# A change to a kernel

A Trainium2 kernel in raw Bass. Each change is traced through the code before it is run; then its result is given, and at the end why.

## The inputs

From the reference program:

~~~python
kernel_name = 'mk_conv_preact_d1_conv_nchw256_988218'
_drawn_inputs = setup_inputs
def setup_inputs(seed: int = 0):
    np.random.seed(seed)
    _w = jnp.asarray
    def _rec_inputs():
        import jax
        import jax.numpy as jnp
        _gk = jax.random.key(seed)
        x = -0.000125 + 0.9999 * jax.random.normal(jax.random.fold_in(_gk, 1), (8, 256, 128, 128), jnp.float32)
        return x
    x = _rec_inputs()
    def _L0_conv_setup():
        import jax, jax.numpy as jnp
        import numpy as np
        B, C, H, W = (8, 256, 128, 128)
        HEADS = 16
        HEADC = C // HEADS
        EPS = 1e-05
        def _layernorm(x, w, b):
            mean = jnp.mean(x, axis=-1, keepdims=True)
            std = jnp.std(x, axis=-1, keepdims=True, ddof=1)
            return (x - mean) / (std + EPS) * w + b
        key = jax.random.key(seed)
        k1, k2 = jax.random.split(key)
        x = jax.random.normal(k1, (B, C, H, W), dtype=jnp.float32)
        w_qkv = jax.random.normal(k2, (3 * C, C), dtype=jnp.float32) * (1.0 / np.sqrt(C))
        b_qkv = jnp.zeros((3 * C,), dtype=jnp.float32)
        kln_w = jnp.ones((HEADS, HEADC), dtype=jnp.float32)
        kln_b = jnp.zeros((HEADS, HEADC), dtype=jnp.float32)
        vln_w = jnp.ones((HEADS, HEADC), dtype=jnp.float32)
        vln_b = jnp.zeros((HEADS, HEADC), dtype=jnp.float32)
        return {'x': x, 'w_qkv': w_qkv, 'b_qkv': b_qkv, 'kln_w': kln_w, 'kln_b': kln_b, 'vln_w': vln_w, 'vln_b': vln_b}
    _L0_conv_all = _L0_conv_setup()
    _L0_conv_in = {k: v for k, v in _L0_conv_all.items() if k in ('w_qkv', 'b_qkv', 'kln_w', 'kln_b', 'vln_w', 'vln_b', )}
    del _L0_conv_all
    return {
        "x": x,
        "L0_conv_w_qkv": _L0_conv_in["w_qkv"],
        "L0_conv_b_qkv": _L0_conv_in["b_qkv"],
        "L0_conv_kln_w": _L0_conv_in["kln_w"],
        "L0_conv_kln_b": _L0_conv_in["kln_b"],
        "L0_conv_vln_w": _L0_conv_in["vln_w"],
        "L0_conv_vln_b": _L0_conv_in["vln_b"],
    }
def setup_inputs(seed=0):
    import zlib
    import numpy as np
    out = dict(_drawn_inputs(seed))
    spreads = {'L0_conv_b_qkv': (0.0, 0.1),
     'L0_conv_kln_w': (1.0, 0.2),
     'L0_conv_kln_b': (0.0, 0.1),
     'L0_conv_vln_w': (1.0, 0.2),
     'L0_conv_vln_b': (0.0, 0.1)}
    factors = {}
    for name, (base, spread) in spreads.items():
        noise = np.random.default_rng([zlib.crc32(name.encode()), seed]).standard_normal(out[name].shape)
        drawn = base * np.exp(spread * noise) if base else spread * noise
        out[name] = jnp.asarray(drawn.astype(out[name].dtype))
    for name, factor in factors.items():
        out[name] = (out[name] * factor).astype(out[name].dtype)
    return out
~~~

## The kernel

This version passes the check below. Parts that the changes do not touch are left out, as marked.

~~~python
from contextlib import ExitStack
import concourse.bass as bass
from concourse import mybir
B, C, H, W = 8, 256, 128, 128
N = H * W
HEADS, D = 16, 16
J = D - 1
P = 128
HALVES = C // P
NG = 32
GROUP = C // NG
PAIR = 2 * 3 * D
PAIRS = HEADS // 2
GN_EPS, LN_EPS = 1e-5, 1e-5
KV = 2 * HEADS * J
TILE = 128
GT = 2
STEP = TILE * GT
UNIT = 2 * STEP
SLOT = 2 * UNIT
ISTEPS = N // STEP
IUNITS = N // UNIT
STEPS = B * ISTEPS
PACK = 32
LAG = 5
SHIFT = ISTEPS + LAG
ACC = 3
RING = 72
FREE = 8
KVS = 3
XAS = 3
XSS = 3
OUTS = 3
STATS_OVER = 53
AGGR = STATS_OVER
MEAN = AGGR + 3
FOLD = 10
Y_SCALE = 64.0
W_SCALE = 1024.0
M_SCALE = 2048.0
TINY = 1e-30
C_MASK, C_AVG, C_KEPT = 0, 128, 256
C_HEL, C_QG, C_EG, C_QL, C_EL = 256, 316, 348, 380, 508
C_WIDTH = 636
fp32 = mybir.dt.float32
fp16 = mybir.dt.float16
ALU = mybir.AluOpType
ACT = mybir.ActivationFunctionType
AX = mybir.AxisListType
RMAX = bass.bass_isa.ReduceOp.max
def build(nc, x, w_qkv, b_qkv, kln_w, kln_b, vln_w, vln_b, consts, out):
# ... lines 52 to 54 left out
    with ctx:
        def sb(name, shape, dt):
            return ctx.enter_context(nc.sbuf_tensor(name, shape, dt))
        def sem(name):
            return ctx.enter_context(nc.semaphore(name))
        ring = sb("ring", [P, RING, 2, HALVES, STEP], fp16)
# ... lines 61 to 63 left out
        kv = sb("kv", [P, KVS, GT, 2 * HEADS, D], fp32)
# ... lines 65 to 68 left out
        w_hi = sb("w_hi", [P, HALVES, KV], fp16)
        w_lo = sb("w_lo", [P, HALVES, KV], fp16)
        bias = sb("bias", [P, KV], fp32)
# ... lines 72 to 74 left out
        g_mat = sb("g_mat", [P, 2, C + 1], fp32)
        l_mat = sb("l_mat", [P, 2, P], fp32)
# ... lines 77 to 86 left out
        gn_eps = sb("gn_eps", [P, 1], fp32)
        gl_max = sb("gl_max", [P, 4], fp32)
        gl_scale = sb("gl_scale", [P, 4], fp32)
        gl_inv = sb("gl_inv", [P, 4], fp32)
        row_scale = sb("row_scale", [P, 2], fp32)
        gmean = sb("gmean", [P, 2, HALVES], fp32)
        x_scale = sb("x_scale", [P, 2, HALVES], fp32)
        y_scale = sb("y_scale", [P, 2, HALVES], fp32)
# ... lines 95 to 101 left out
        words = ring[:, :, :, :, :].rearrange("p s l a t -> p (s l a t)").bitcast(fp32)
        room = words[:, 0:FREE * 2 * STEP]
        at = [0]
        def setup_room(rows, width):
            at[0] += width
            assert at[0] <= FREE * 2 * STEP
            return room[0:rows, at[0] - width:at[0]]
        tab2 = setup_room(P, C_WIDTH - C_KEPT)
        wt = setup_room(PAIR, PAIRS * (C + 1)).rearrange("p (t n) -> p t n", t=PAIRS)
        ones = setup_room(1, P)
        brow = setup_room(1, KV)
        klw = setup_room(PAIR, PAIRS)
        klb = setup_room(PAIR, PAIRS)
        lk = setup_room(PAIR, PAIRS * 32).rearrange("p (t n) -> p t n", t=PAIRS)
        vlw = setup_room(P, C)
        vlb = setup_room(P, C)
        wmax = setup_room(P, 3 * 32).rearrange("p (a n) -> p a n", a=3)
        amax = setup_room(P, 32)
        alpha = setup_room(P, 32)
        w0 = C_WIDTH - C_KEPT
        ws = room[:, w0:w0 + KV]
        prod = ctx.enter_context(nc.psum_tensor("prod", [P, 4, 512], fp32))
        blend = ctx.enter_context(nc.psum_tensor("blend", [P, 2, 512], fp32))
        acc = ctx.enter_context(nc.psum_tensor("acc", [P, 512], fp32))
        small = ctx.enter_context(nc.psum_tensor("small", [P, 512], fp32))
        hel = tab2[0:PAIR, C_HEL - C_KEPT:C_HEL - C_KEPT + 60].rearrange("p (v x) -> p v x", v=2)
        avg = tab[:, C_AVG:C_AVG + P]
        mask = tab[:, C_MASK:C_MASK + P]
        consts_in = sem("consts_in")
        setup_cleared = sem("setup_cleared")
        setup_ident = sem("setup_ident")
        setup_w = sem("setup_w")
        setup_g = sem("setup_g")
        setup_lk = sem("setup_lk")
        setup_amax = sem("setup_amax")
        setup_wmax = sem("setup_wmax")
        setup_brow = sem("setup_brow")
        setup_rows = sem("setup_rows")
        setup_scale = sem("setup_scale")
        setup_done = sem("setup_done")
        act_setup = sem("act_setup")
        first_in = [sem(f"first_in{i}") for i in range(N // SLOT)]
        xa_in = [sem(f"xa_in{i}") for i in range(XAS)]
        xs_in = [sem(f"xs_in{i}") for i in range(XSS)]
        stored = [sem(f"stored{i}") for i in range(OUTS)]
        stats_done = sem("stats_done")
        chan_ready = sem("chan_ready")
        group_sum = sem("group_sum")
        std_ready = sem("std_ready")
        scale_ready = sem("scale_ready")
        normed = sem("normed")
        hi_ready = sem("hi_ready")
        split_ready = sem("split_ready")
# ... lines 155 to 178 left out
        def first_slot(i):
            at = (FREE + 4 * i) * 2 * STEP
            return words[:, at:at + HALVES * SLOT].rearrange("p (a t) -> p a t", a=HALVES)
        def unit_x(v):
            if v < IUNITS:
                return first_slot(v // 2)[:, :, (v % 2) * UNIT:(v % 2 + 1) * UNIT]
            return xa[:, v % XAS, :, :]
        def step_x(s):
            return unit_x(s // 2)[:, :, (s % 2) * STEP:(s % 2 + 1) * STEP]
        def y_hi(s):
            return ring[:, s % RING, 0, :, :]
        def y_lo(s):
            return ring[:, s % RING, 1, :, :]
        def loads_of(v):
            return v // XAS - (IUNITS + (v - IUNITS) % XAS) // XAS + 1
        def chunks(j):
            n = 2 * IUNITS
            return range(n * min(j, STATS_OVER) // STATS_OVER, n * min(j + 1, STATS_OVER) // STATS_OVER)
        @block.sync
        def _(sp):
            for i in range(N // SLOT):
                sp.dma_start(first_slot(i), x_v[0, :, :, i * SLOT:(i + 1) * SLOT]).then_inc(first_in[i], 16)
            def load_unit(v):
                if v - XAS >= IUNITS:
                    sp.wait_ge(split_ready, 2 * (v - XAS) + 2)
                b, u = v // IUNITS, v % IUNITS
                sp.dma_start(xa[:, v % XAS, :, :], x_v[b, :, :, u * UNIT:(u + 1) * UNIT])\
                  .then_inc(xa_in[v % XAS], 16)
            def load_chunk(b, c):
                n = (b - 1) * 2 * IUNITS + c
                if n >= XSS:
                    sp.wait_ge(stats_done, 2 * IUNITS + n - XSS + 1)
                sp.dma_start(xs[:, n % XSS, :], x_v[b, :, c % 2, c // 2 * UNIT:(c // 2 + 1) * UNIT])\
                  .then_inc(xs_in[n % XSS], 16)
            def store(k):
                b, u, half = k // ISTEPS, k % ISTEPS // 2, k % 2
                sp.wait_ge(evacuated, k + 1)
                sp.dma_start(out_v[b, :, half, u * UNIT:(u + 1) * UNIT], o_sb[:, k % OUTS, :])\
                  .then_inc(stored[k % OUTS], 16)
            sp.wait_ge(setup_done, 1)
            for c in range(XSS):
                load_chunk(1, c)
            for s in range(STEPS + SHIFT):
                v = (s + 6) // 2
                if s % 2 == 0 and IUNITS <= v < B * IUNITS:
                    load_unit(v)
                b, j = (s + 2) // ISTEPS, (s + 2) % ISTEPS
                if b + 1 < B:
                    for c in chunks(j):
                        if b > 0 or c >= XSS:
                            load_chunk(b + 1, c)
                if s >= SHIFT:
                    store(s - SHIFT)
            for i in range(OUTS):
                sp.wait_ge(stored[i], 16 * len(range(i, STEPS, OUTS)))
        @block.gpsimd
        def _(pool):
            nc.gpsimd.memset(klw, 0.0)
            nc.gpsimd.memset(klb, 0.0).then_inc(setup_cleared, 1)
            nc.gpsimd.memset(ident[:, :], 1.0).then_inc(setup_cleared, 1)
            pool.wait_ge(setup_cleared, 2)
            nc.gpsimd.affine_select(ident[:, :], ident[:, :], [[-1, P]], ALU.is_equal, 0.0, base=0,
                                    channel_multiplier=1).then_inc(setup_ident, 1)
            pool.wait_ge(setup_wmax, 1)
            nc.gpsimd.partition_all_reduce(amax, wmax[:, 0, :], P, RMAX).then_inc(setup_amax, 1)
            def low(s):
                pool.wait_ge(hi_ready, s + 1)
                nc.gpsimd.tensor_tensor(y_lo(s), step_x(s), y_hi(s), ALU.subtract).then_inc(split_ready, 1)
            def sigmas(s):
                pool.wait_ge(sigma_ready, s + 1)
                i = s % KVS
                nc.gpsimd.tensor_tensor(kv[:, i, :, :, J], sigma[:, i, :, :],
                                        eps_h[:, None, :].to_broadcast([P, GT, 2 * HEADS]),
                                        ALU.add).then_inc(pool_sig, 1)
                pool.wait_ge(pool_sig, s + 1)
                nc.gpsimd.tensor_tensor(sig_kv[:, i, :, :], kv[:, i, :, 0:HEADS, J],
                                        kv[:, i, :, HEADS:, J], ALU.mult).then_inc(sig_kv_ready, 1)
            def scale_v(s):
                pool.wait_ge(inv_ready, s + 1)
                i = s % KVS
                v = kv[:, i, :, HEADS:, :]
                nc.gpsimd.tensor_tensor(v, v, inv_kv[:, i, :, :, None].to_broadcast([P, GT, HEADS, D]),
                                        ALU.mult).then_inc(v_scaled, 1)
            low(0)
            low(1)
            for w in range(STEPS + 1):
                if w >= 1:
                    sigmas(w - 1)
                if w + 2 < STEPS:
                    low(w + 2)
                if w >= 1:
                    scale_v(w - 1)
        @block.scalar
        def _(act):
            act.dma_start(tab[:, :], consts[:, 0:C_KEPT]).then_inc(consts_in, 16)
            act.dma_start(tab2, consts[:, C_KEPT:]).then_inc(consts_in, 16)
            with nc.allow_non_contiguous_dma(reason="small parameters"):
                act.dma_start(wt[:, :, 0:C], w_qkv.rearrange("(t p) c -> p t c", p=PAIR)).then_inc(consts_in, 16)
                act.dma_start(wt[:, :, C:C + 1], b_qkv.rearrange("(t p one) -> p t one", p=PAIR, one=1)).then_inc(consts_in, 16)
                act.dma_start(vlw, vln_w.rearrange("(one h) d -> one (h d)", one=1).to_broadcast([P, C])).then_inc(consts_in, 16)
                act.dma_start(vlb, vln_b.rearrange("(one h) d -> one (h d)", one=1).to_broadcast([P, C])).then_inc(consts_in, 16)
                act.wait_ge(setup_cleared, 1)
                for row in range(2):
                    q0 = row * 3 * D
                    act.dma_start(klw[q0:q0 + D, :], kln_w.rearrange("(t r) d -> r d t", r=2)[row]).then_inc(consts_in, 16)
                    act.dma_start(klb[q0:q0 + D, :], kln_b.rearrange("(t r) d -> r d t", r=2)[row]).then_inc(consts_in, 16)
            act.wait_ge(setup_g, 1)
            nc.scalar.activation(g_mat[:, 0, :], blend[:, 0, 0:C + 1], ACT.Copy).then_inc(act_setup, 1)
            nc.scalar.activation(g_mat[:, 1, :], blend[:, 1, 0:C + 1], ACT.Copy).then_inc(act_setup, 1)
            def group_std(b):
                act.wait_ge(group_sum, 2 * b + 2)
                nc.scalar.activation(x_scale[:, b % 2, :], small[:, 0:HALVES], ACT.Sqrt,
                                     scale=1.0 / Y_SCALE ** 2, bias=gn_eps[:, 0:1]).then_inc(std_ready, 1)
            def normalise(v, a):
                b = v // IUNITS
                if v % IUNITS == 0 and a == 0:
                    act.wait_ge(scale_ready, b + 1)
                if v >= IUNITS:
                    act.wait_ge(xa_in[v % XAS], 16 * loads_of(v))
                t = unit_x(v)[:, a, :]
                nc.scalar.activation(t, t, ACT.Identity, scale=y_scale[:, b % 2, a:a + 1],
                                     bias=y_shift[:, b % 2, a:a + 1]).then_inc(normed, 1)
            def high(s):
                act.wait_ge(normed, 2 * (s // 2) + 2)
                if FREE <= s < RING:
                    act.wait_ge(split_ready, s - FREE + 4)
                if s >= RING:
                    act.wait_ge(mixed, (s - RING) // 2 * 2 + 2)
                nc.scalar.activation(y_hi(s), step_x(s), ACT.Copy).then_inc(hi_ready, 1)
            def squares(s):
                act.wait_ge(biased, s + 1)
                if s >= 1:
                    act.wait_ge(summed, s)
                nc.scalar.activation(sq[:, :].rearrange("p (t h j) -> p t h j", t=GT, j=J),
                                     kv[:, s % KVS, :, :, 0:J], ACT.Square).then_inc(squared, 1)
            def roots(s):
                act.wait_ge(summed, s + 1)
                t = sigma[:, s % KVS, :, :]
                nc.scalar.activation(t, t, ACT.Sqrt, scale=1.0 / (D - 1)).then_inc(sigma_ready, 1)
            def evacuate(k):
                b, half = k // ISTEPS, k % 2
                if k % ISTEPS == 0:
                    act.wait_ge(shift_ready, b + 1)
                if k >= OUTS:
                    act.wait_ge(stored[k % OUTS], 16 * (k // OUTS))
                act.wait_ge(mixed, k + 1)
                nc.scalar.activation(o_sb[:, k % OUTS, :], blend[:, half, :], ACT.Identity,
                                     scale=out_scale[:, b % 2, half:half + 1],
                                     bias=shift[:, b % 2, half:half + 1]).then_inc(evacuated, 1)
            def copy_u(b):
                act.wait_ge(u_prod, b + 1)
                nc.scalar.activation(u_mat[:, :, 0:C], small[:, :].rearrange("p (g c) -> p g c", g=2),
                                     ACT.Copy).then_inc(u_ready, 1)
                nc.scalar.activation(u_mat[:, :, C:C + 1], acc[:, 2 * P:2 * P + 2].rearrange("p (g c) -> p g c", g=2),
                                     ACT.Copy).then_inc(u_ready, 1)
            group_std(0)
            normalise(0, 0)
            normalise(0, 1)
            high(0)
            high(1)
            normalise(1, 0)
            normalise(1, 1)
            high(2)
            normalise(2, 0)
            for w in range(STEPS + SHIFT - 1):
                b, j = w // ISTEPS, w % ISTEPS
                v, a = ((w + 5) // 2, 0) if w % 2 else ((w + 4) // 2, 1)
                if v < B * IUNITS:
                    normalise(v, a)
                if w < STEPS:
                    squares(w)
# ... lines 350 to 360 left out
        def _(dve):
            count = [0]
            def own(ins):
                count[0] += 1
                ins.then_inc(dve_step, 1)
                dve.wait_ge(dve_step, count[0])
            def first_stats(slots):
                for i in slots:
                    dve.wait_ge(first_in[i], 16)
                    for half in range(HALVES):
                        for h in range(SLOT // UNIT):
                            dve.bn_stats(stats[:, half, 2 * i + h, :],
                                         first_slot(i)[:, half, h * UNIT:(h + 1) * UNIT]).then_inc(stats_done, 1)
            dve.memset(ones, 1.0)
            dve.memset(acc[:, :], 0.0)
            dve.wait_ge(consts_in, 16 * 10)
            qg = tab2[0:PAIR, C_QG - C_KEPT:C_QG - C_KEPT + 32]
            eg = tab2[0:PAIR, C_EG - C_KEPT:C_EG - C_KEPT + 32]
            for t in range(PAIRS):
                own(dve.tensor_scalar(lk[:, t, :], qg, klw[:, t:t + 1], None, ALU.mult))
            for t in range(PAIRS):
                ins = dve.scalar_tensor_tensor(lk[:, t, :], eg, klb[:, t:t + 1], lk[:, t, :], ALU.mult, ALU.add)
            ins.then_inc(setup_lk, 1)
            for g in range(2):
                w_g, b_g = vlw[:, g * P:(g + 1) * P], vlb[:, g * P:(g + 1) * P]
                own(dve.tensor_tensor(l_mat[:, g, :], tab2[:, C_QL - C_KEPT:C_QL - C_KEPT + P], w_g, ALU.mult))
                own(dve.tensor_tensor(b_g, tab2[:, C_EL - C_KEPT:C_EL - C_KEPT + P], b_g, ALU.mult))
                own(dve.tensor_tensor(l_mat[:, g, :], l_mat[:, g, :], b_g, ALU.add))
            first_stats(range(0, 3))
            dve.wait_ge(setup_w, 1)
            dve.tensor_copy(brow, prod[0:1, 2, 0:KV]).then_inc(setup_brow, 1)
            first_stats(range(3, 4))
            dve.wait_ge(setup_w, 2)
            for i, bank in enumerate((0, 1, 3)):
                own(dve.tensor_reduce(wmax[:, i, :], prod[:, bank, 0:KV].rearrange("p (h j) -> p h j", j=J),
                                      AX.X, ALU.max, apply_absolute_value=True))
            own(dve.tensor_tensor(wmax[:, 0, :], wmax[:, 0, :], wmax[:, 1, :], ALU.max))
            dve.tensor_tensor(wmax[:, 0, :], wmax[:, 0, :], wmax[:, 2, :], ALU.max).then_inc(setup_wmax, 1)
            dve.wait_ge(act_setup, 2)
            own(dve.tensor_reduce(gl_max[:, 0:2], g_mat[:, :, 0:C], AX.X, ALU.max, apply_absolute_value=True))
            dve.tensor_reduce(gl_max[:, 2:4], l_mat[:, :, :], AX.X, ALU.max, apply_absolute_value=True).then_inc(setup_rows, 1)
            first_stats(range(4, 6))
            dve.wait_ge(setup_scale, 1)
            own(dve.tensor_scalar(gl_scale[:, :], small[:, 0:4], float(N), TINY, ALU.mult, ALU.max))
            own(dve.reciprocal(gl_inv[:, :], gl_scale[:, :]))
            for g in range(2):
                own(dve.tensor_scalar(g_mat[:, g, :], g_mat[:, g, :], gl_inv[:, g:g + 1], None, ALU.mult))
                own(dve.tensor_scalar(l_mat[:, g, :], l_mat[:, g, :], gl_inv[:, 2 + g:3 + g], None, ALU.mult))
            own(dve.tensor_tensor(row_scale[:, :], gl_scale[:, 0:2], gl_scale[:, 2:4], ALU.mult))
            dve.wait_ge(setup_amax, 1)
            own(dve.tensor_scalar(amax, amax, TINY, None, ALU.max))
            own(dve.reciprocal(alpha, amax))
            own(dve.tensor_scalar(eps_h[:, :], alpha, LN_EPS * W_SCALE * Y_SCALE, None, ALU.mult))
            own(dve.tensor_scalar(alpha, alpha, W_SCALE, None, ALU.mult))
            heads = alpha[:, :, None].to_broadcast([P, 2 * HEADS, J])
            for a in range(HALVES):
                own(dve.tensor_tensor(ws.rearrange("p (h j) -> p h j", j=J),
                                      prod[:, a, 0:KV].rearrange("p (h j) -> p h j", j=J), heads, ALU.mult))
                own(dve.tensor_copy(w_hi[:, a, :], ws))
                own(dve.tensor_tensor(w_lo[:, a, :], ws, w_hi[:, a, :], ALU.subtract))
            own(dve.tensor_tensor(ws.rearrange("p (h j) -> p h j", j=J),
                                  prod[:, 3, 0:KV].rearrange("p (h j) -> p h j", j=J), heads, ALU.mult))
            own(dve.tensor_scalar(bias[:, :], ws, Y_SCALE, None, ALU.mult))
            dve.memset(gn_eps[:, :], GN_EPS / Y_SCALE ** 2).then_inc(setup_done, 1)
            def chunk_stats(b, c):
                n = (b - 1) * 2 * IUNITS + c
                dve.wait_ge(xs_in[n % XSS], 16 * (n // XSS + 1))
                dve.bn_stats(stats[:, c % 2, c // 2, :], xs[:, n % XSS, :]).then_inc(stats_done, 1)
            def channel_stats(b, a):
                if a == 0:
                    dve.wait_ge(stats_done, 2 * IUNITS * (b + 1))
                ins = dve.bn_aggr(chan[:, a, :], stats[:, a, :, :])
                if a == HALVES - 1:
                    ins.then_inc(chan_ready, 1)
            def group_mean(b):
                dve.wait_ge(group_sum, 2 * b + 1)
                own(dve.tensor_copy(gmean[:, b % 2, :], small[:, 0:HALVES]))
                own(dve.tensor_tensor(dev[:, :], chan[:, :, 0], gmean[:, b % 2, :], ALU.subtract))
                own(dve.tensor_tensor(dev2[:, :], dev[:, :], dev[:, :], ALU.mult))
                dve.tensor_tensor(dev[:, :], dev2[:, :], chan[:, :, 1], ALU.add).then_inc(chan_ready, 1)
            def group_scale(b):
                i = b % 2
                dve.wait_ge(std_ready, b + 1)
                own(dve.reciprocal(y_scale[:, i, :], x_scale[:, i, :]))
                dve.scalar_tensor_tensor(y_shift[:, i, :], gmean[:, i, :], -1.0, y_scale[:, i, :],
                                         ALU.mult, ALU.mult).then_inc(scale_ready, 1)
            def fold_rows(b):
                i = b % 2
# ... lines 449 to 458 left out
                dve.tensor_scalar(s_mat[:, 0, :], ident[:, :], f_row[:, 0:1], None, ALU.mult)
                dve.tensor_scalar(s_mat[:, 1, :], ident[:, :], f_row[:, 1:2], None, ALU.mult).then_inc(fold_ready, 1)
            def fold(b):
                dve.wait_ge(fold_prod, b + 1)
                dve.tensor_tensor(l_sc[:, :, :], l_mat[:, :, :],
                                  small[:, 0:2 * P].rearrange("p (g c) -> p g c", g=2), ALU.mult)
                dve.tensor_scalar(d_mat[:, 0, :], ident[:, :], d_row[:, 0:1], None, ALU.mult)
                dve.tensor_scalar(d_mat[:, 1, :], ident[:, :], d_row[:, 1:2], None, ALU.mult).then_inc(folded, 1)
            def add_bias(s):
                if s >= KVS:
                    dve.wait_ge(kv_done, s - KVS + 1)
                dve.wait_ge(projected, s + 1)
                dve.tensor_tensor(
                    kv[:, s % KVS, :, :, 0:J],
                    prod[:, 2 * (s % 2):2 * (s % 2) + 2, 0:KV].rearrange("p t (h j) -> p t h j", j=J),
                    bias[:, :].rearrange("p (h j) -> p h j", j=J)[:, None, :, :].to_broadcast([P, GT, 2 * HEADS, J]),
                    ALU.add).then_inc(biased, 1)
            def sum_squares(s):
                dve.wait_ge(squared, s + 1)
                dve.tensor_reduce(sigma[:, s % KVS, :, :],
                                  sq[:, :].rearrange("p (t h j) -> p t h j", t=GT, j=J),
                                  AX.X, ALU.add).then_inc(summed, 1)
            def invert(s):
                dve.wait_ge(sig_kv_ready, s + 1)
                dve.reciprocal(inv_kv[:, s % KVS, :, :], sig_kv[:, s % KVS, :, :]).then_inc(inv_ready, 1)
            def read_sums(b):
                dve.wait_ge(kv_done, ISTEPS * (b + 1))
                dve.tensor_tensor(s_mat[:, :, :], acc[:, 0:2 * P].rearrange("p (g c) -> p g c", g=2),
                                  mask[:, None, :].to_broadcast([P, 2, P]), ALU.mult).then_inc(s_ready, 1)
            def split_m(b):
                dve.wait_ge(m_prod, b + 1)
                hi = m_hi[:, b % 2, :, :, :].rearrange("p g a c -> p (g a c)")
                lo = m_lo[:, b % 2, :, :, :].rearrange("p g a c -> p (g a c)")
                own(dve.tensor_scalar(hi, small[:, :], M_SCALE, None, ALU.mult))
                dve.scalar_tensor_tensor(lo, small[:, :], M_SCALE, hi, ALU.mult, ALU.subtract).then_inc(m_ready, 1)
            def out_shift(b):
                i = b % 2
                dve.wait_ge(shift_prod, b + 1)
                own(dve.tensor_tensor(shift[:, i, :], small[:, 0:HALVES], total[:, i, :], ALU.mult))
                dve.tensor_tensor(shift[:, i, :], shift[:, i, :], gmean[:, i, :], ALU.add).then_inc(shift_ready, 1)
            first_stats(range(6, N // SLOT))
            for a in range(HALVES):
                channel_stats(0, a)
            group_mean(0)
            group_scale(0)
            for w in range(STEPS + 4):
                b, j = w // ISTEPS, w % ISTEPS
                if w < STEPS:
                    add_bias(w)
                if 1 <= w <= STEPS:
                    invert(w - 1)
                if j == 1 and b >= 1:
# ... lines 511 to 531 left out
        def _(pe):
            pe.wait_ge(consts_in, 16 * 10)
            pe.wait_ge(setup_lk, 1)
            for t in range(PAIRS):
                for a in range(HALVES):
                    o = prod[:, a, 0:KV].rearrange("p (v x) -> p v x", v=2)[:, :, 30 * t:30 * t + 30]
                    pe.matmul(o, wt[:, t, a * P:(a + 1) * P], hel, start=True, stop=True)
                o = prod[0:1, 2, 0:KV].rearrange("p (v x) -> p v x", v=2)[:, :, 30 * t:30 * t + 30]
                ins = pe.matmul(o, wt[:, t, C:C + 1], hel, start=True, stop=True)
            ins.then_inc(setup_w, 1)
            for t in range(PAIRS):
                r = 32 * (t % 4)
                ins = pe.matmul(blend[r:r + 32, t // 4, 0:C + 1], lk[:, t, :], wt[:, t, :], start=True, stop=True)
            ins.then_inc(setup_g, 1)
            pe.wait_ge(setup_brow, 1)
            pe.matmul(prod[:, 3, 0:KV], ones, brow, start=True, stop=True).then_inc(setup_w, 1)
            pe.wait_ge(setup_rows, 1)
            pe.matmul(small[:, 0:4], mask, gl_max[:, :], start=True, stop=True).then_inc(setup_scale, 1)
            pe.wait_ge(setup_ident, 1)
            pe.wait_ge(setup_done, 1)
            def mean_over_group(b):
                pe.wait_ge(chan_ready, 2 * b + 1)
                pe.matmul(small[:, 0:HALVES], avg, chan[:, :, 0], start=True, stop=True).then_inc(group_sum, 1)
            def square_over_group(b):
                pe.wait_ge(chan_ready, 2 * b + 2)
                pe.matmul(small[:, 0:HALVES], avg, dev[:, :], start=True, stop=True).then_inc(group_sum, 1)
            def project(s, t):
                if t == 0:
                    pe.wait_ge(split_ready, s + 1)
                    if s >= 2:
                        pe.wait_ge(biased, s - 1)
                o = prod[:, 2 * (s % 2) + t, 0:KV]
                tok = slice(t * TILE, (t + 1) * TILE)
                for a in range(HALVES):
                    hi, lo = y_hi(s)[:, a, tok], y_lo(s)[:, a, tok]
                    pe.matmul(o, hi, w_hi[:, a, :], start=a == 0, stop=False)
                    pe.matmul(o, hi, w_lo[:, a, :], start=False, stop=False)
                    ins = pe.matmul(o, lo, w_hi[:, a, :], start=False, stop=a == HALVES - 1)
                if t == GT - 1:
                    ins.then_inc(projected, 1)
            def accumulate(s):
                pe.wait_ge(v_scaled, s + 1)
# ... lines 574 to 577 left out
                for t in range(GT):
                    for g in range(2):
                        for r in range(0, P, PACK):
                            h = 8 * g + r // D
                            ins = pe.matmul(acc[r:r + PACK, g * P + r:g * P + r + PACK],
# ... lines 583 to 586 left out
                                            skip_group_check=True)
                ins.then_inc(kv_done, 1)
            def mix(k):
                b, u, half = k // ISTEPS, k // 2, k % 2
# ... lines 591 to 595 left out
                for a in range(HALVES):
# ... lines 597 to 599 left out
                    ins = pe.matmul(blend[:, half, :], m_lo[:, b % 2, half, a, :], hi, start=False,
                                    stop=a == HALVES - 1)
                ins.then_inc(mixed, 1)
            def spread_rows(b):
                pe.wait_ge(fold_ready, b + 1)
                for g in range(2):
                    ins = pe.matmul(small[:, g * P:(g + 1) * P], mask, s_mat[:, g, :], start=True, stop=True)
                ins.then_inc(fold_prod, 1)
            def multiply_u(b):
                pe.wait_ge(s_ready, b + 1)
                for g in range(2):
                    pe.matmul(small[:, g * C:(g + 1) * C], s_mat[:, g, :], g_mat[:, g, 0:C], start=True, stop=True)
                for g in range(2):
                    ins = pe.matmul(acc[:, 2 * P + g:2 * P + g + 1], s_mat[:, g, :], g_mat[:, g, C:C + 1],
                                    start=True, stop=True, skip_group_check=True)
                ins.then_inc(u_prod, 1)
            def multiply_m(b):
                pe.wait_ge(u_ready, 2 * (b + 1))
                pe.wait_ge(folded, b + 1)
                for g in range(2):
                    for a in range(HALVES):
                        o = small[:, g * C + a * P:g * C + (a + 1) * P]
                        ins = pe.matmul(o, u_mat[:, g, a * P:(a + 1) * P], l_sc[:, g, :], start=True, stop=a != g)
                        if a == g:
                            ins = pe.matmul(o, ident[:, :], d_mat[:, g, :], start=False, stop=True)
                ins.then_inc(m_prod, 1)
            def multiply_shift(b):
                pe.wait_ge(m_ready, b + 1)
                for g in range(2):
                    ins = pe.matmul(small[:, g:g + 1], l_sc[:, g, :], u_mat[:, g, C:C + 1], start=True, stop=True)
                ins.then_inc(shift_prod, 1)
            mean_over_group(0)
            square_over_group(0)
            for s in range(STEPS + SHIFT):
                b, j = s // ISTEPS, s % ISTEPS
                if s >= SHIFT:
                    mix(s - SHIFT)
                if b + 1 < B and j == MEAN:
                    mean_over_group(b + 1)
                if b + 1 < B and j == MEAN + 1:
# ... lines 640 to 675 left out
_INS = ["x", "L0_conv_w_qkv", "L0_conv_b_qkv", "L0_conv_kln_w", "L0_conv_kln_b", "L0_conv_vln_w", "L0_conv_vln_b"]
def kernel(**inputs):
# ... lines 678 to 683 left out
    for name in _INS:
        a = _np.ascontiguousarray(inputs[name])
        arrays[f"in_{name}"] = a
        args.append(nc.dram_tensor(f"in_{name}", a.shape, _mybir.dt.from_np(a.dtype), kind="ExternalInput").ap())
    tables = _tables()
    arrays["in_tables"] = tables
    args.append(nc.dram_tensor("in_tables", tables.shape, fp32, kind="ExternalInput").ap())
    args.append(nc.dram_tensor("out_0", (B, C, H, W), fp32, kind="ExternalOutput").ap())
# ... lines 692 to 695 left out
~~~

## The check

Each version is built for the chip and then run in the instruction-level simulator with its race detector on. The run must end, and the outputs must be finite and agree with the reference within bounds. A version can fail by a data race, a semaphore race, a deadlock, NaN or inf, wrong values, a read of memory that it has not written, or a refusal by the build. The simulator fills memory that was never written with NaN and refuses most reads of bytes that still belong to an earlier tile. The race detector takes semaphore waits and drains, with what follows from them, as order. Queue order serves between TensorE's matmuls and transposes, except in the row-tile case below; on another engine it does not order a compute instruction's write after an earlier compute instruction's read, whatever the distance. It also counts as data races, when nothing orders them, two engines on one PSUM bank and 32-partition quadrant, reads included; two matmuls from different row tiles of one tiling mode into one bank and quadrant; and two Pool instructions in which different Q7 cores both read or both write the same 16 partitions, the cores being counted from each operand's start partition. A wait on an engine's compute instruction covers its earlier compute instructions. Most reads of SBUF or PSUM bytes last written under another tensor's name are refused, padding included.

## Change 1, to the kernel above

~~~diff
--- before.py
+++ after.py
@@ -119,7 +119,10 @@
         amax = setup_room(P, 32)
         alpha = setup_room(P, 32)
         w0 = C_WIDTH - C_KEPT
-        ws = room[:, w0:w0 + KV]
+        ws = room[:, w0:w0 + 3 * KV].rearrange("p (i n) -> p i n", i=3)
+        lk2 = kv[0:PAIR, 0, :, :, :].rearrange("p a h j -> p (a h j)")[:, 0:PAIRS * 32]\
+            .rearrange("p (t n) -> p t n", t=PAIRS)
+        l_mat2 = kv[:, 1, :, :, :].rearrange("p a h j -> p (a h j)")[:, 0:2 * P].rearrange("p (g c) -> p g c", g=2)
         prod = ctx.enter_context(nc.psum_tensor("prod", [P, 4, 512], fp32))
         blend = ctx.enter_context(nc.psum_tensor("blend", [P, 2, 512], fp32))
         acc = ctx.enter_context(nc.psum_tensor("acc", [P, 512], fp32))
@@ -130,6 +133,17 @@
         consts_in = sem("consts_in")
         setup_cleared = sem("setup_cleared")
         setup_ident = sem("setup_ident")
+        setup_lkw = sem("setup_lkw")
+        setup_lkb = sem("setup_lkb")
+        setup_lw = sem("setup_lw")
+        setup_lb = sem("setup_lb")
+        setup_l = sem("setup_l")
+        setup_copied = sem("setup_copied")
+        setup_alpha = sem("setup_alpha")
+        setup_ws = sem("setup_ws")
+        setup_hi = sem("setup_hi")
+        setup_lo = sem("setup_lo")
+        setup_inv = sem("setup_inv")
         setup_w = sem("setup_w")
         setup_g = sem("setup_g")
         setup_lk = sem("setup_lk")
@@ -138,7 +152,6 @@
         setup_brow = sem("setup_brow")
         setup_rows = sem("setup_rows")
         setup_scale = sem("setup_scale")
-        setup_done = sem("setup_done")
         act_setup = sem("act_setup")
         first_in = [sem(f"first_in{i}") for i in range(N // SLOT)]
         xa_in = [sem(f"xa_in{i}") for i in range(XAS)]
@@ -197,6 +210,8 @@
         @block.sync
         def _(sp):
             for i in range(N // SLOT):
+                if i == 1:
+                    sp.wait_ge(consts_in, 16 * 10)
                 sp.dma_start(first_slot(i), x_v[0, :, :, i * SLOT:(i + 1) * SLOT]).then_inc(first_in[i], 16)
             def load_unit(v):
                 if v - XAS >= IUNITS:
@@ -215,7 +230,6 @@
                 sp.wait_ge(evacuated, k + 1)
                 sp.dma_start(out_v[b, :, half, u * UNIT:(u + 1) * UNIT], o_sb[:, k % OUTS, :])\
                   .then_inc(stored[k % OUTS], 16)
-            sp.wait_ge(setup_done, 1)
             for c in range(XSS):
                 load_chunk(1, c)
             for s in range(STEPS + SHIFT):
@@ -239,8 +253,38 @@
             pool.wait_ge(setup_cleared, 2)
             nc.gpsimd.affine_select(ident[:, :], ident[:, :], [[-1, P]], ALU.is_equal, 0.0, base=0,
                                     channel_multiplier=1).then_inc(setup_ident, 1)
+            pool.wait_ge(consts_in, 16 * 10)
+            qg = tab2[0:PAIR, C_QG - C_KEPT:C_QG - C_KEPT + 32]
+            eg = tab2[0:PAIR, C_EG - C_KEPT:C_EG - C_KEPT + 32]
+            wide = [PAIR, PAIRS, 32]
+            nc.gpsimd.tensor_tensor(lk, qg[:, None, :].to_broadcast(wide), klw[:, :, None].to_broadcast(wide),
+                                    ALU.mult).then_inc(setup_lkw, 1)
+            nc.gpsimd.tensor_tensor(lk2, eg[:, None, :].to_broadcast(wide), klb[:, :, None].to_broadcast(wide),
+                                    ALU.mult).then_inc(setup_lkb, 1)
+            pool.wait_ge(setup_lkw, 1)
+            pool.wait_ge(setup_lkb, 1)
+            nc.gpsimd.tensor_tensor(lk, lk, lk2, ALU.add).then_inc(setup_lk, 1)
+            ql = tab2[:, C_QL - C_KEPT:C_QL - C_KEPT + P]
+            el = tab2[:, C_EL - C_KEPT:C_EL - C_KEPT + P]
+            wide = [P, 2, P]
+            nc.gpsimd.tensor_tensor(l_mat[:, :, :], ql[:, None, :].to_broadcast(wide),
+                                    vlw.rearrange("p (g c) -> p g c", g=2), ALU.mult).then_inc(setup_lw, 1)
+            nc.gpsimd.tensor_tensor(l_mat2, el[:, None, :].to_broadcast(wide),
+                                    vlb.rearrange("p (g c) -> p g c", g=2), ALU.mult).then_inc(setup_lb, 1)
+            pool.wait_ge(setup_lw, 1)
+            pool.wait_ge(setup_lb, 1)
+            nc.gpsimd.tensor_tensor(l_mat[:, :, :], l_mat[:, :, :], l_mat2, ALU.add).then_inc(setup_l, 1)
             pool.wait_ge(setup_wmax, 1)
             nc.gpsimd.partition_all_reduce(amax, wmax[:, 0, :], P, RMAX).then_inc(setup_amax, 1)
+            pool.wait_ge(setup_alpha, 1)
+            pool.wait_ge(setup_copied, 3)
+            for i in range(3):
+                w = ws[:, i, :].rearrange("p (h j) -> p h j", j=J)
+                nc.gpsimd.tensor_tensor(w, w, alpha[:, :, None].to_broadcast([P, 2 * HEADS, J]),
+                                        ALU.mult).then_inc(setup_ws, 1)
+            for a in range(HALVES):
+                pool.wait_ge(setup_hi, a + 1)
+                nc.gpsimd.tensor_tensor(w_lo[:, a, :], ws[:, a, :], w_hi[:, a, :], ALU.subtract).then_inc(setup_lo, 1)
             def low(s):
                 pool.wait_ge(hi_ready, s + 1)
                 nc.gpsimd.tensor_tensor(y_lo(s), step_x(s), y_hi(s), ALU.subtract).then_inc(split_ready, 1)
@@ -282,9 +326,19 @@
                     q0 = row * 3 * D
                     act.dma_start(klw[q0:q0 + D, :], kln_w.rearrange("(t r) d -> r d t", r=2)[row]).then_inc(consts_in, 16)
                     act.dma_start(klb[q0:q0 + D, :], kln_b.rearrange("(t r) d -> r d t", r=2)[row]).then_inc(consts_in, 16)
+            act.wait_ge(setup_w, 1)
+            nc.scalar.activation(brow, prod[0:1, 2, 0:KV], ACT.Copy).then_inc(setup_brow, 1)
             act.wait_ge(setup_g, 1)
             nc.scalar.activation(g_mat[:, 0, :], blend[:, 0, 0:C + 1], ACT.Copy).then_inc(act_setup, 1)
             nc.scalar.activation(g_mat[:, 1, :], blend[:, 1, 0:C + 1], ACT.Copy).then_inc(act_setup, 1)
+            nc.scalar.activation(ws[:, 0, :], prod[:, 0, 0:KV], ACT.Copy).then_inc(setup_copied, 1)
+            nc.scalar.activation(ws[:, 1, :], prod[:, 1, 0:KV], ACT.Copy).then_inc(setup_copied, 1)
+            act.wait_ge(setup_w, 2)
+            nc.scalar.activation(ws[:, 2, :], prod[:, 3, 0:KV], ACT.Copy).then_inc(setup_copied, 1)
+            act.wait_ge(setup_ws, 3)
+            for a in range(HALVES):
+                nc.scalar.activation(w_hi[:, a, :], ws[:, a, :], ACT.Copy).then_inc(setup_hi, 1)
+            nc.scalar.activation(bias[:, :], ws[:, 2, :], ACT.Copy, scale=Y_SCALE).then_inc(setup_hi, 1)
             def group_std(b):
                 act.wait_ge(group_sum, 2 * b + 2)
                 nc.scalar.activation(x_scale[:, b % 2, :], small[:, 0:HALVES], ACT.Sqrt,
@@ -333,7 +387,6 @@
                                      ACT.Copy).then_inc(u_ready, 1)
             group_std(0)
             normalise(0, 0)
-            normalise(0, 1)
             high(0)
             high(1)
             normalise(1, 0)
@@ -373,23 +426,8 @@
                                          first_slot(i)[:, half, h * UNIT:(h + 1) * UNIT]).then_inc(stats_done, 1)
             dve.memset(ones, 1.0)
             dve.memset(acc[:, :], 0.0)
-            dve.wait_ge(consts_in, 16 * 10)
-            qg = tab2[0:PAIR, C_QG - C_KEPT:C_QG - C_KEPT + 32]
-            eg = tab2[0:PAIR, C_EG - C_KEPT:C_EG - C_KEPT + 32]
-            for t in range(PAIRS):
-                own(dve.tensor_scalar(lk[:, t, :], qg, klw[:, t:t + 1], None, ALU.mult))
-            for t in range(PAIRS):
-                ins = dve.scalar_tensor_tensor(lk[:, t, :], eg, klb[:, t:t + 1], lk[:, t, :], ALU.mult, ALU.add)
-            ins.then_inc(setup_lk, 1)
-            for g in range(2):
-                w_g, b_g = vlw[:, g * P:(g + 1) * P], vlb[:, g * P:(g + 1) * P]
-                own(dve.tensor_tensor(l_mat[:, g, :], tab2[:, C_QL - C_KEPT:C_QL - C_KEPT + P], w_g, ALU.mult))
-                own(dve.tensor_tensor(b_g, tab2[:, C_EL - C_KEPT:C_EL - C_KEPT + P], b_g, ALU.mult))
-                own(dve.tensor_tensor(l_mat[:, g, :], l_mat[:, g, :], b_g, ALU.add))
-            first_stats(range(0, 3))
-            dve.wait_ge(setup_w, 1)
-            dve.tensor_copy(brow, prod[0:1, 2, 0:KV]).then_inc(setup_brow, 1)
-            first_stats(range(3, 4))
+            dve.memset(gn_eps[:, :], GN_EPS / Y_SCALE ** 2)
+            first_stats(range(0, 9))
             dve.wait_ge(setup_w, 2)
             for i, bank in enumerate((0, 1, 3)):
                 own(dve.tensor_reduce(wmax[:, i, :], prod[:, bank, 0:KV].rearrange("p (h j) -> p h j", j=J),
@@ -397,31 +435,21 @@
             own(dve.tensor_tensor(wmax[:, 0, :], wmax[:, 0, :], wmax[:, 1, :], ALU.max))
             dve.tensor_tensor(wmax[:, 0, :], wmax[:, 0, :], wmax[:, 2, :], ALU.max).then_inc(setup_wmax, 1)
             dve.wait_ge(act_setup, 2)
+            dve.wait_ge(setup_l, 1)
             own(dve.tensor_reduce(gl_max[:, 0:2], g_mat[:, :, 0:C], AX.X, ALU.max, apply_absolute_value=True))
             dve.tensor_reduce(gl_max[:, 2:4], l_mat[:, :, :], AX.X, ALU.max, apply_absolute_value=True).then_inc(setup_rows, 1)
-            first_stats(range(4, 6))
-            dve.wait_ge(setup_scale, 1)
-            own(dve.tensor_scalar(gl_scale[:, :], small[:, 0:4], float(N), TINY, ALU.mult, ALU.max))
-            own(dve.reciprocal(gl_inv[:, :], gl_scale[:, :]))
-            for g in range(2):
-                own(dve.tensor_scalar(g_mat[:, g, :], g_mat[:, g, :], gl_inv[:, g:g + 1], None, ALU.mult))
-                own(dve.tensor_scalar(l_mat[:, g, :], l_mat[:, g, :], gl_inv[:, 2 + g:3 + g], None, ALU.mult))
-            own(dve.tensor_tensor(row_scale[:, :], gl_scale[:, 0:2], gl_scale[:, 2:4], ALU.mult))
             dve.wait_ge(setup_amax, 1)
             own(dve.tensor_scalar(amax, amax, TINY, None, ALU.max))
             own(dve.reciprocal(alpha, amax))
             own(dve.tensor_scalar(eps_h[:, :], alpha, LN_EPS * W_SCALE * Y_SCALE, None, ALU.mult))
-            own(dve.tensor_scalar(alpha, alpha, W_SCALE, None, ALU.mult))
-            heads = alpha[:, :, None].to_broadcast([P, 2 * HEADS, J])
-            for a in range(HALVES):
-                own(dve.tensor_tensor(ws.rearrange("p (h j) -> p h j", j=J),
-                                      prod[:, a, 0:KV].rearrange("p (h j) -> p h j", j=J), heads, ALU.mult))
-                own(dve.tensor_copy(w_hi[:, a, :], ws))
-                own(dve.tensor_tensor(w_lo[:, a, :], ws, w_hi[:, a, :], ALU.subtract))
-            own(dve.tensor_tensor(ws.rearrange("p (h j) -> p h j", j=J),
-                                  prod[:, 3, 0:KV].rearrange("p (h j) -> p h j", j=J), heads, ALU.mult))
-            own(dve.tensor_scalar(bias[:, :], ws, Y_SCALE, None, ALU.mult))
-            dve.memset(gn_eps[:, :], GN_EPS / Y_SCALE ** 2).then_inc(setup_done, 1)
+            dve.tensor_scalar(alpha, alpha, W_SCALE, None, ALU.mult).then_inc(setup_alpha, 1)
+            dve.wait_ge(setup_scale, 1)
+            own(dve.tensor_scalar(gl_scale[:, :], small[:, 0:4], float(N), TINY, ALU.mult, ALU.max))
+            own(dve.reciprocal(gl_inv[:, :], gl_scale[:, :]))
+            own(dve.tensor_tensor(row_scale[:, :], gl_scale[:, 0:2], gl_scale[:, 2:4], ALU.mult))
+            for g in range(2):
+                dve.tensor_scalar(g_mat[:, g, :], g_mat[:, g, :], gl_inv[:, g:g + 1], None, ALU.mult)
+                dve.tensor_scalar(l_mat[:, g, :], l_mat[:, g, :], gl_inv[:, 2 + g:3 + g], None, ALU.mult)
             def chunk_stats(b, c):
                 n = (b - 1) * 2 * IUNITS + c
                 dve.wait_ge(xs_in[n % XSS], 16 * (n // XSS + 1))
@@ -496,11 +524,15 @@
                 dve.wait_ge(shift_prod, b + 1)
                 own(dve.tensor_tensor(shift[:, i, :], small[:, 0:HALVES], total[:, i, :], ALU.mult))
                 dve.tensor_tensor(shift[:, i, :], shift[:, i, :], gmean[:, i, :], ALU.add).then_inc(shift_ready, 1)
-            first_stats(range(6, N // SLOT))
+            first_stats(range(9, N // SLOT))
             for a in range(HALVES):
                 channel_stats(0, a)
             group_mean(0)
             group_scale(0)
+            dve.wait_ge(scale_ready, 1)
+            first_half = unit_x(0)[:, 1, :]
+            dve.tensor_scalar(first_half, first_half, gmean[:, 0, 1:2], y_scale[:, 0, 1:2],
+                              ALU.subtract, ALU.mult).then_inc(normed, 1)
             for w in range(STEPS + 4):
                 b, j = w // ISTEPS, w % ISTEPS
                 if w < STEPS:
@@ -548,7 +580,8 @@
             pe.wait_ge(setup_rows, 1)
             pe.matmul(small[:, 0:4], mask, gl_max[:, :], start=True, stop=True).then_inc(setup_scale, 1)
             pe.wait_ge(setup_ident, 1)
-            pe.wait_ge(setup_done, 1)
+            pe.wait_ge(setup_hi, 3)
+            pe.wait_ge(setup_lo, 2)
             def mean_over_group(b):
                 pe.wait_ge(chan_ready, 2 * b + 1)
                 pe.matmul(small[:, 0:HALVES], avg, chan[:, :, 0], start=True, stop=True).then_inc(group_sum, 1)
@@ -628,8 +661,14 @@
                 for g in range(2):
                     ins = pe.matmul(small[:, g:g + 1], l_sc[:, g, :], u_mat[:, g, C:C + 1], start=True, stop=True)
                 ins.then_inc(shift_prod, 1)
+            def unread(count):
+                for _ in range(count):
+                    pe.matmul(blend[:, 0, 0:KV], w_hi[:, 0, 0:P], w_hi[:, 1, :], start=True, stop=True)
+            pe.wait_ge(stats_done, 48)
+            unread(24)
             mean_over_group(0)
             square_over_group(0)
+            unread(16)
             for s in range(STEPS + SHIFT):
                 b, j = s // ISTEPS, s % ISTEPS
                 if s >= SHIFT:
~~~

### Trace

1. Hunks in order.
- `ws` becomes three rows of 480 words in `room`. `lk2` and `l_mat2` are views of `kv` slots 0 and 1.
- Eleven semaphores are added (`setup_inv` has no use) and `setup_done` goes.
- SP holds first slots 1 onward for `consts_in` 160, and loses its `setup_done` wait before `load_chunk(1, c)`.
- Pool takes over `lk`, `l_mat`, the `ws` scaling and `w_lo`.
- ACT takes over `brow`, the copies of `prod` banks 0, 1, 3 into `ws`, `w_hi` and `bias`. It loses `normalise(0, 1)`.
- DVE loses those pieces. `gn_eps` and `first_stats(0..8)` come early, the `g_mat`/`l_mat` scaling comes late, and a DVE normalise of unit 0 half 1 is added.
- PE waits `setup_hi` 3 and `setup_lo` 2, then `unread` writes `blend` bank 0.

2. Room layout. `w0` = 636 − 256 = 380, so `ws` spans words 380 to 1820. `tab2` ends at 380 and `wt` is 380 to 2436 on partitions 0..95; `ones` starts at 2436. So `ws` overlaps only `wt`. Does ACT overwrite `wt` while PE still reads it? The last reads of `wt` are the `blend` matmuls, whose last one raises `setup_g`. ACT runs `act.wait_ge(setup_g, 1)` before the first `ws` copy, and TensorE completes matmuls in program order, so the overlap closes.

3. Pool's `lk` and `l_mat`. `consts_in` has 2 + 2 + 2 + 4 = 10 DMAs, 160 in all, and `pool.wait_ge(consts_in, 16 * 10)` precedes the first read. `klw` rows no DMA fills come from the memset covered by `setup_cleared`. `lk2` takes 8·32 = 256 of the 1024 words in `kv` slot 0; `l_mat2` takes 256 of slot 1. Both are written under the name `kv` before being read, with `setup_lkw`/`setup_lkb` and `setup_lw`/`setup_lb` waited before the adds. All operands start at partition 0 in SBUF, so cores match and Pool touches no PSUM. The later `add_bias(0)` write to `kv` follows `projected`, which follows PE's `setup_lk` and `setup_lo` waits. This is clean.

4. Setup waits for a cycle. ACT needs `setup_ws` 3 from Pool; Pool needs `setup_alpha` from DVE; DVE needs `setup_amax` from Pool, `act_setup` 2 from earlier ACT instructions, and `setup_l` from earlier Pool instructions. Pool's all-reduce needs `setup_wmax`, which DVE raises after `setup_w` 2. PE raises that after `setup_brow`, ACT's first copy. `setup_scale` follows `setup_rows`, raised before DVE waits on it. No cycle exists.

5. PSUM accesses of the moved copies, bank by bank. `prod` is four banks of 512 fp32 over 128 partitions.
- Bank 2: ACT reads it for `brow`; DVE no longer does. PE at that time writes `blend` and then `prod` bank 3 after `setup_brow`. No shared bank.
- Banks 0 and 1: ACT runs `nc.scalar.activation(ws[:, 0, :], prod[:, 0, 0:KV], ACT.Copy)` and its twin for bank 1, after `setup_w` 1 and `setup_g` 1.
- Bank 3: ACT copies it after `act.wait_ge(setup_w, 2)`.
- DVE runs `own(dve.tensor_reduce(wmax[:, i, :], prod[:, bank, 0:KV]...` for banks 0, 1, 3, after `first_stats(range(0, 9))` and `dve.wait_ge(setup_w, 2)`.

6. Does anything order ACT's reads of these banks against DVE's? Forward, ACT to DVE: DVE's waits before the reductions are `first_in[0..8]`, its own steps and `setup_w` 2. `setup_w` 2 comes from PE's `ones` matmul, which waits `setup_brow`; that carries only ACT's `brow` copy, which stands before the `ws` copies. `dve.wait_ge(act_setup, 2)` comes after the reductions, and `act_setup` covers ACT's compute only through the two `g_mat` copies. `setup_copied` is waited on by Pool alone. Backward, DVE to ACT: ACT's waits before the copies are `setup_cleared`, raised by Pool, and `setup_w` and `setup_g`, both raised by PE, none depending on DVE's reductions. The first ACT wait that follows DVE work is `setup_ws` 3, after all three copies.

7. So six accesses over three banks, all four quadrants, have no order. For bank 3 both engines are released by the same value, `setup_w` = 2. In practice the nine slots of statistics may delay DVE, but that is duration, and semaphores do not record it. The Trainium skill, on its PSUM page, says that ScalarE reading a bank and quadrant at the same time as VectorE reads it raises a collision error, reads against reads included. The check counts exactly this pair as a data race. The finding stands.

8. Room reuse by `high(0)`. It writes ring slot 0, words 0 to 255, over `tab2`; later steps cover the rest of `room`. ACT first waits `group_sum` 2, which is behind PE's `setup_hi` 3 and `setup_lo` 2, hence behind Pool's last `ws` read, ACT's `bias` and DVE's `setup_alpha`. No late reader of `room` remains.

9. `normed` with two incrementers. `high(0)` waits 2: one increment from `normalise(0, 0)`, one from DVE. ACT cannot issue `normalise(1, 0)` before that wait passes, so only these two can meet it. `high(2)` needs 4, all of the increments so far. Values: (x − gmean)·y_scale equals x·y_scale + y_shift. DVE waits `scale_ready` 1 first, and `stats_done` 64 has covered the `bn_stats` reads of that half.

10. Statistics counts. Slots 0..8 give 36, slots 9..15 give 28, total 64 = 2·IUNITS. PE's `stats_done` 48 is met inside the second range, after DVE's `setup_scale` wait, which PE has already satisfied.

11. `unread` writes `blend` bank 0 from initialised `w_hi`, M = 128, N = 480, one bank. ACT's earlier reads of that bank are ordered through `act_setup`, then `setup_rows`, then PE. The first later mix follows on the same engine. `small` is rewritten by `mean_over_group(0)` only after `chan_ready`, behind DVE's `gl_scale` read. The unwaited `g_mat` and `l_mat` scalings are covered by later DVE waits such as `scale_ready`.

12. `project(0)` rewrites `prod` after `split_ready`, which is behind all setup readers. SP's early `load_chunk` writes `xs`, which no setup line uses; its allocation line is left out.

13. Weighing: one fault remains, ACT against DVE reading `prod` banks 0, 1 and 3 during setup, unordered on every schedule. It is met before any output exists. The forecast is a data race report.

Verdict before the run: it fails with a data race (chance of passing: 7 in 100).

### Result

The version failed with a data race.

~~~text
RaceCondition: Single-core race (core 0)
READ(ring) without proper synchronization with prior op WRITE(ring) which is DVE instruction #1, but this READ is only synchronized with DVE instructions through #0.
Prior Instruction I-13222 : DVE Memset out=[dt.float32@ring_set+2436:[[36864, 1], [1, 128]]] mode=Const constant=1065353216 
Current Instruction I-18190 :  PE Matmult wait:S[setup_brow]>=1 out=[dt.float32@prod_set+1536:[[2048, 128], [1, 480]]] in=[dt.float32@ring_set+2564:[[36864, 1], [1, 480]], dt.float32@ring_set+2436:[[36864, 1], [1, 128]]] start_tensor_calc=True stop_tensor_calc=True tile_size=(32, 128) tile_position=(0, 0)  update:S[setup_w]++1
~~~

## Trying a fix

The prior op is DVE instruction #1, `dve.memset(ones, 1.0)`: 128 words at `ring` offset 2436. The current op is PE's `pe.matmul(prod[:, 3, 0:KV], ones, brow, ...)`, whose wait is `setup_brow`. Formerly DVE raised `setup_brow` and `setup_lk`, both after the memset. The change gave the `brow` copy to ACT and `lk` to Pool, so no wait leads from this memset to PE. A repair must carry the memset's completion to PE; the unused `setup_inv`, renamed, does so without delaying `setup_brow`. The same handover slipped at `prod` banks 0, 1 and 3, where ACT's copies and DVE's reductions are unordered, as steps 6 and 7 found. Waiting for `setup_copied` 3 on DVE, after the statistics, orders all six reads and leaves ACT's copies free.

~~~diff
--- before.py
+++ after.py
@@ -144,5 +144,5 @@
         setup_hi = sem("setup_hi")
         setup_lo = sem("setup_lo")
-        setup_inv = sem("setup_inv")
+        setup_ones = sem("setup_ones")
         setup_w = sem("setup_w")
         setup_g = sem("setup_g")
@@ -425,9 +425,10 @@
                             dve.bn_stats(stats[:, half, 2 * i + h, :],
                                          first_slot(i)[:, half, h * UNIT:(h + 1) * UNIT]).then_inc(stats_done, 1)
-            dve.memset(ones, 1.0)
+            dve.memset(ones, 1.0).then_inc(setup_ones, 1)
             dve.memset(acc[:, :], 0.0)
             dve.memset(gn_eps[:, :], GN_EPS / Y_SCALE ** 2)
             first_stats(range(0, 9))
             dve.wait_ge(setup_w, 2)
+            dve.wait_ge(setup_copied, 3)
             for i, bank in enumerate((0, 1, 3)):
                 own(dve.tensor_reduce(wmax[:, i, :], prod[:, bank, 0:KV].rearrange("p (h j) -> p h j", j=J),
@@ -577,4 +578,5 @@
             ins.then_inc(setup_g, 1)
             pe.wait_ge(setup_brow, 1)
+            pe.wait_ge(setup_ones, 1)
             pe.matmul(prod[:, 3, 0:KV], ones, brow, start=True, stop=True).then_inc(setup_w, 1)
             pe.wait_ge(setup_rows, 1)
~~~

`setup_ones` is raised by an instruction that waits for nothing, so PE reads finished data and no cycle arises. `setup_copied` 3 needs only `setup_w`, `setup_g` and earlier ACT work, none of which needs DVE's reductions, so DVE cannot deadlock and the three banks are read in turn. The semaphore count is unchanged. The remaining risk is another lost DVE order that this first report hid, or a left-out line such as the `xs` allocation; both look small. Chance of passing: 84 in 100.

The patched version passed the check.

The run confirms that the check finds no race, deadlock or wrong value in the patched version, which was not run on a chip. Both added waits are real order, so the patch cures. It gives up only the overlap of DVE's reductions with ACT's copies, on different banks as well. The `setup_copied` hunk was not tested alone and so is not proven needed. Filling `ones` on Pool before `setup_lk` would serve for the reported pair.

## Why change 1 failed

The rule comes from the message and the check: a wait on an engine's compute instruction covers that engine's earlier compute instructions, and other engines' work only through what it waited for. Before the change, PE's waits for `setup_lk` and `setup_brow` covered the unmarked memset as well. In the failing version Pool and ACT raise them without having waited on DVE. The overview page of the Trainium skill calls engines unsynchronized except through semaphores, so a chip is exposed too. The memset probably ends long before the parameter loads, so actual harm is unclear.

The trace in hindsight. The forecast of a data race was right, but by a cause other than the reported one: steps 5 to 7 blame ACT and DVE on `prod`, not `ones`. Step 13, "one fault remains", is false: the reported pair is a second. Step 6 came closest, noting that `setup_brow` "carries only ACT's `brow` copy", yet never asked who writes the matmul's other operand. The `prod` pair looks real from the printed code, but no message names it and the patched version mended both at once. Step 12 rested on a left-out line for `xs`. The passing run supports steps 3, 4, 8, 9 and 11 in the simulator.

To carry over. When a change moves the producer of a semaphore to another engine, list every earlier instruction of the old engine that the wait covered, unchanged memsets included, and check that each still has a path to every access that relied on that wait, whether a read or a later write.
